# Softmax denominators of the first attention layer: joining of partial sums moved from GpSimd to TensorE, with the semaphore counts that go with it

A Trainium2 kernel in raw Bass, reviewed for correctness before it was run.

## The reference

~~~python
import numpy as np
import jax
import jax.numpy as jnp
def _softmax(x, axis=-1):
    return jax.nn.softmax(x, axis=axis)
def _gelu(x):
    return jax.nn.gelu(x, approximate=True)
def _silu(x):
    return jax.nn.silu(x)
def _sigmoid(x):
    return jax.nn.sigmoid(x)
def _layernorm(x, axis=-1, eps=1e-05):
    m = jnp.mean(x, axis=axis, keepdims=True)
    v = jnp.var(x, axis=axis, keepdims=True)
    return (x - m) / jnp.sqrt(v + eps)
def _scatter_add(tgt, idx, src, axis=0):
    return tgt.at[idx].add(src)
def _segment_sum(src, seg, n):
    return jax.ops.segment_sum(src, seg, n)
kernel_name = 'mk_seq_preln_d2_jaxref_r8_ee3305'
def setup_inputs(seed: int=0):
    np.random.seed(seed)
    _w = jnp.asarray
    def _L0_attn_setup():
        import jax, jax.numpy as jnp
        import numpy as np
        import math
        D_MODEL, N_HEADS, D_K, D_C, D_HR = (128, 8, 128, 32, 32)
        B, S = (4, 256)
        key = jax.random.key(seed)
        ks = jax.random.split(key, 17)
        def lin(k, fan_in, fan_out):
            lim = 1.0 / math.sqrt(fan_in)
            kw, kb = jax.random.split(k)
            W = jax.random.uniform(kw, (fan_in, fan_out), jnp.float32, -lim, lim)
            b = jax.random.uniform(kb, (fan_out,), jnp.float32, -lim, lim)
            return (W, b)
        W_DQ, b_DQ = lin(ks[0], D_MODEL, D_C)
        W_UQ, b_UQ = lin(ks[1], D_C, N_HEADS * D_K)
        W_DKV, b_DKV = lin(ks[2], D_MODEL, D_C)
        W_UK, b_UK = lin(ks[3], D_C, N_HEADS * D_K)
        W_UV, b_UV = lin(ks[4], D_C, N_HEADS * D_K)
        W_QR, b_QR = lin(ks[5], D_C, N_HEADS * D_HR)
        W_KR, b_KR = lin(ks[6], D_MODEL, D_HR)
        W_O, b_O = lin(ks[7], N_HEADS * D_K, D_MODEL)
        h_t = jax.random.normal(ks[8], (B, S, D_MODEL), jnp.float32)
        return {'h_t': h_t, 'W_DQ': W_DQ, 'b_DQ': b_DQ, 'W_UQ': W_UQ, 'b_UQ': b_UQ, 'W_DKV': W_DKV, 'b_DKV': b_DKV, 'W_UK': W_UK, 'b_UK': b_UK, 'W_UV': W_UV, 'b_UV': b_UV, 'W_QR': W_QR, 'b_QR': b_QR, 'W_KR': W_KR, 'b_KR': b_KR, 'W_O': W_O, 'b_O': b_O}
    _L0_attn_in = _L0_attn_setup()
    def _L0_ffn_setup():
        import jax, jax.numpy as jnp
        import numpy as np
        TOP_K = 2
        key = jax.random.key(seed)
        ks = jax.random.split(key, 6)
        B, S, D, BN, E = (32, 256, 128, 64, 8)
        return {'x': jax.random.normal(ks[0], (B, S, D), dtype=jnp.float32), 'gate_w': jax.random.normal(ks[1], (E, D), dtype=jnp.float32) * 0.02, 'down_w': jax.random.normal(ks[2], (E, BN, D), dtype=jnp.float32) * 0.02, 'down_b': jax.random.normal(ks[3], (E, BN), dtype=jnp.float32) * 0.02, 'up_w': jax.random.normal(ks[4], (E, D, BN), dtype=jnp.float32) * 0.02, 'up_b': jax.random.normal(ks[5], (E, D), dtype=jnp.float32) * 0.02}
    _L0_ffn_in = _L0_ffn_setup()
    def _L1_attn_setup():
        import jax, jax.numpy as jnp
        import numpy as np
        HEADS = 16
        DIM_HEAD = 64
        ANCHORS = 64
        DIM = 128
        INNER = HEADS * DIM_HEAD
        SCALE = DIM_HEAD ** (-0.5)
        key = jax.random.key(seed)
        ks = jax.random.split(key, 5)
        b, n = (8, 512)
        x = jax.random.normal(ks[0], (b, n, DIM), dtype=jnp.float32)
        W_emb = jax.random.normal(ks[1], (2 * INNER, DIM), dtype=jnp.float32) * DIM ** (-0.5)
        W_anchor = jax.random.normal(ks[2], (ANCHORS, DIM_HEAD), dtype=jnp.float32) * DIM_HEAD ** (-0.5)
        W_out = jax.random.normal(ks[3], (DIM, INNER), dtype=jnp.float32) * INNER ** (-0.5)
        b_out = jnp.zeros((DIM,), dtype=jnp.float32)
        return {'x': x, 'W_emb': W_emb, 'W_anchor': W_anchor, 'W_out': W_out, 'b_out': b_out}
    _L1_attn_in = _L1_attn_setup()
    def _L1_ffn_setup():
        import jax, jax.numpy as jnp
        import numpy as np
        B, S, D, M, E, K = (2, 256, 128, 176, 8, 2)
        key = jax.random.key(seed)
        k0, k1, k2, k3, k4 = jax.random.split(key, 5)
        scale = 0.02
        return {'x': jax.random.normal(k0, (B, S, D), dtype=jnp.float32), 'w_gate': jax.random.normal(k1, (D, E), dtype=jnp.float32) * scale, 'w_g': jax.random.normal(k2, (E, D, M), dtype=jnp.float32) * scale, 'w_u': jax.random.normal(k3, (E, D, M), dtype=jnp.float32) * scale, 'w_d': jax.random.normal(k4, (E, M, D), dtype=jnp.float32) * scale}
    _L1_ffn_in = _L1_ffn_setup()
    _d = {'L0_attn_h_t': _L0_attn_in['h_t'], 'L0_attn_W_DQ': _L0_attn_in['W_DQ'], 'L0_attn_b_DQ': _L0_attn_in['b_DQ'], 'L0_attn_W_UQ': _L0_attn_in['W_UQ'], 'L0_attn_b_UQ': _L0_attn_in['b_UQ'], 'L0_attn_W_DKV': _L0_attn_in['W_DKV'], 'L0_attn_b_DKV': _L0_attn_in['b_DKV'], 'L0_attn_W_UK': _L0_attn_in['W_UK'], 'L0_attn_b_UK': _L0_attn_in['b_UK'], 'L0_attn_W_UV': _L0_attn_in['W_UV'], 'L0_attn_b_UV': _L0_attn_in['b_UV'], 'L0_attn_W_QR': _L0_attn_in['W_QR'], 'L0_attn_b_QR': _L0_attn_in['b_QR'], 'L0_attn_W_KR': _L0_attn_in['W_KR'], 'L0_attn_b_KR': _L0_attn_in['b_KR'], 'L0_attn_W_O': _L0_attn_in['W_O'], 'L0_attn_b_O': _L0_attn_in['b_O'], 'L0_ffn_gate_w': _L0_ffn_in['gate_w'], 'L0_ffn_down_w': _L0_ffn_in['down_w'], 'L0_ffn_down_b': _L0_ffn_in['down_b'], 'L0_ffn_up_w': _L0_ffn_in['up_w'], 'L0_ffn_up_b': _L0_ffn_in['up_b'], 'L1_attn_W_emb': _L1_attn_in['W_emb'], 'L1_attn_W_anchor': _L1_attn_in['W_anchor'], 'L1_attn_W_out': _L1_attn_in['W_out'], 'L1_attn_b_out': _L1_attn_in['b_out'], 'L1_ffn_w_gate': _L1_ffn_in['w_gate'], 'L1_ffn_w_g': _L1_ffn_in['w_g'], 'L1_ffn_w_u': _L1_ffn_in['w_u'], 'L1_ffn_w_d': _L1_ffn_in['w_d']}
    _x0 = _d['L0_attn_h_t']
    _d['L0_attn_h_t'] = jax.random.normal(jax.random.fold_in(jax.random.key(seed), 1), (1, 2048, 128), dtype=_x0.dtype)
    del _x0
    return _d
def reference(L0_attn_h_t, L0_attn_W_DQ, L0_attn_b_DQ, L0_attn_W_UQ, L0_attn_b_UQ, L0_attn_W_DKV, L0_attn_b_DKV, L0_attn_W_UK, L0_attn_b_UK, L0_attn_W_UV, L0_attn_b_UV, L0_attn_W_QR, L0_attn_b_QR, L0_attn_W_KR, L0_attn_b_KR, L0_attn_W_O, L0_attn_b_O, L0_ffn_gate_w, L0_ffn_down_w, L0_ffn_down_b, L0_ffn_up_w, L0_ffn_up_b, L1_attn_W_emb, L1_attn_W_anchor, L1_attn_W_out, L1_attn_b_out, L1_ffn_w_gate, L1_ffn_w_g, L1_ffn_w_u, L1_ffn_w_d):
    def _L0_attn_ref(h_t, W_DQ, b_DQ, W_UQ, b_UQ, W_DKV, b_DKV, W_UK, b_UK, W_UV, b_UV, W_QR, b_QR, W_KR, b_KR, W_O, b_O):
        import jax, jax.numpy as jnp
        import numpy as np
        import math
        D_MODEL, N_HEADS, D_K, D_C, D_HR = (128, 8, 128, 32, 32)
        B, S = (4, 256)
        b, s, _ = h_t.shape
        c_q = h_t @ W_DQ + b_DQ
        c_kv = h_t @ W_DKV + b_DKV
        q_c = (c_q @ W_UQ + b_UQ).reshape(b, s, N_HEADS, D_K).transpose(0, 2, 1, 3)
        k_c = (c_kv @ W_UK + b_UK).reshape(b, s, N_HEADS, D_K).transpose(0, 2, 1, 3)
        v_c = (c_kv @ W_UV + b_UV).reshape(b, s, N_HEADS, D_K).transpose(0, 2, 1, 3)
        q_r = (c_q @ W_QR + b_QR).reshape(b, s, N_HEADS, D_HR).transpose(0, 2, 1, 3)
        k_r = (h_t @ W_KR + b_KR)[:, None, :, :]
        k_r = jnp.broadcast_to(k_r, (b, N_HEADS, s, D_HR))
        q = jnp.concatenate([q_c, q_r], axis=-1)
        k = jnp.concatenate([k_c, k_r], axis=-1)
        scale = 1.0 / math.sqrt(D_K + D_HR)
        scores = jnp.einsum('bhsd,bhtd->bhst', q, k) * scale
        attn = jax.nn.softmax(scores, axis=-1)
        o = jnp.einsum('bhst,bhtd->bhsd', attn, v_c)
        o = o.transpose(0, 2, 1, 3).reshape(b, s, N_HEADS * D_K)
        return o @ W_O + b_O
    def _L0_ffn_ref(x, gate_w, down_w, down_b, up_w, up_b):
        import jax, jax.numpy as jnp
        import numpy as np
        TOP_K = 2
        pooled = x.mean(axis=1)
        gate = jax.nn.softmax(pooled @ gate_w.T, axis=-1)
        top_w, top_i = jax.lax.top_k(gate, TOP_K)
        top_w = top_w / (top_w.sum(axis=-1, keepdims=True) + 1e-08)
        Wd = down_w[top_i]
        bd = down_b[top_i]
        Wu = up_w[top_i]
        bu = up_b[top_i]
        h = jax.nn.gelu(jnp.einsum('bsd,bkcd->bksc', x, Wd) + bd[:, :, None, :], approximate=False)
        h = h * top_w[:, :, None, None]
        out = jnp.einsum('bksc,bkdc->bsd', h, Wu)
        out = out + (top_w[:, :, None] * bu).sum(axis=1)[:, None, :]
        return out
    def _L1_attn_ref(x, W_emb, W_anchor, W_out, b_out):
        import jax, jax.numpy as jnp
        import numpy as np
        HEADS = 16
        DIM_HEAD = 64
        ANCHORS = 64
        DIM = 128
        INNER = HEADS * DIM_HEAD
        SCALE = DIM_HEAD ** (-0.5)
        b, n, _ = x.shape
        emb = x @ W_emb.T
        qk, v = jnp.split(emb, 2, axis=-1)
        qk = qk.reshape(b, n, HEADS, DIM_HEAD).transpose(0, 2, 1, 3)
        v = v.reshape(b, n, HEADS, DIM_HEAD).transpose(0, 2, 1, 3)
        anchor_B = qk @ W_anchor.T * SCALE
        attn = jax.nn.softmax(anchor_B, axis=-1)
        s = jnp.sum(attn, axis=-2)
        recip = s ** (-1.0)
        recip = jnp.where(jnp.isinf(recip), 0.0, recip)
        out = jnp.einsum('bhna,bhnd->bhad', attn, v)
        out = recip[..., None] * out
        out = jnp.einsum('bhna,bhad->bhnd', attn, out)
        out = out.transpose(0, 2, 1, 3).reshape(b, n, INNER)
        return out @ W_out.T + b_out
    def _L1_ffn_ref(x, w_gate, w_g, w_u, w_d):
        import jax, jax.numpy as jnp
        import numpy as np
        B, S, D, M, E, K = (2, 256, 128, 176, 8, 2)
        scores = x @ w_gate
        topk_scores, topk_idx = jax.lax.top_k(scores, K)
        topk_probs = jax.nn.softmax(topk_scores, axis=-1)
        gating = jnp.sum(jax.nn.one_hot(topk_idx, E, dtype=topk_probs.dtype) * topk_probs[..., None], axis=-2)
        hidden = jax.nn.silu(jnp.einsum('bsd,edm->ebsm', x, w_g)) * jnp.einsum('bsd,edm->ebsm', x, w_u)
        expert_out = jnp.einsum('ebsm,emd->ebsd', hidden, w_d)
        y = jnp.einsum('bse,ebsd->bsd', gating, expert_out)
        return y
    x = L0_attn_h_t
    x = x + _L0_attn_ref(_layernorm(x, axis=-1), L0_attn_W_DQ, L0_attn_b_DQ, L0_attn_W_UQ, L0_attn_b_UQ, L0_attn_W_DKV, L0_attn_b_DKV, L0_attn_W_UK, L0_attn_b_UK, L0_attn_W_UV, L0_attn_b_UV, L0_attn_W_QR, L0_attn_b_QR, L0_attn_W_KR, L0_attn_b_KR, L0_attn_W_O, L0_attn_b_O)
    x = x + _L0_ffn_ref(_layernorm(x, axis=-1), L0_ffn_gate_w, L0_ffn_down_w, L0_ffn_down_b, L0_ffn_up_w, L0_ffn_up_b)
    x = x + _L1_attn_ref(_layernorm(x, axis=-1), L1_attn_W_emb, L1_attn_W_anchor, L1_attn_W_out, L1_attn_b_out)
    x = x + _L1_ffn_ref(_layernorm(x, axis=-1), L1_ffn_w_gate, L1_ffn_w_g, L1_ffn_w_u, L1_ffn_w_d)
    return x
_drawn_inputs = setup_inputs
def setup_inputs(seed=0):
    import zlib
    import numpy as np
    out = dict(_drawn_inputs(seed))
    spreads = {'L1_attn_b_out': (0.0, 0.1)}
    factors = {'L0_attn_W_DQ': 8.0,
     'L0_attn_b_DQ': 8.0,
     'L0_attn_W_UQ': 8.0,
     'L0_attn_b_UQ': 8.0,
     'L0_attn_W_DKV': 8.0,
     'L0_attn_b_DKV': 2.761,
     'L0_attn_W_UK': 8.0,
     'L0_attn_b_UK': 8.0,
     'L0_attn_W_QR': 8.0,
     'L0_attn_b_QR': 8.0,
     'L0_attn_W_KR': 8.0,
     'L0_attn_b_KR': 8.0,
     'L0_ffn_gate_w': 2.871,
     'L0_ffn_down_w': 4.33,
     'L0_ffn_down_b': 8.0,
     'L0_ffn_up_w': 4.204,
     'L0_ffn_up_b': 2.973,
     'L1_attn_W_anchor': 8.0,
     'L1_ffn_w_gate': 8.0,
     'L1_ffn_w_g': 8.0,
     'L1_ffn_w_u': 8.0,
     'L1_ffn_w_d': 8.0}
    for name, (base, spread) in spreads.items():
        noise = np.random.default_rng([zlib.crc32(name.encode()), seed]).standard_normal(out[name].shape)
        drawn = base * np.exp(spread * noise) if base else spread * noise
        out[name] = jnp.asarray(drawn.astype(out[name].dtype))
    for name, factor in factors.items():
        out[name] = (out[name] * factor).astype(out[name].dtype)
    return out
~~~

## The kernel before

This version passed the check below.

Parts that the change does not touch are left out, as marked.

~~~python
from contextlib import ExitStack
import concourse.bass as bass
from concourse import mybir
ALU = mybir.AluOpType
ACT = mybir.ActivationFunctionType
AX = mybir.AxisListType
F32 = mybir.dt.float32
F32R = mybir.dt.float32r
U32 = mybir.dt.uint32
P = 128
BLK = 512
TPB = BLK // P
EPS = 1e-5
def build_kernel(nc, d, out):
    S, D = d["L0_attn_h_t"].shape[1:]
    NT = S // P
    NB = S // BLK
    C = d["L0_attn_W_DQ"].shape[1]
    H = d["L0_attn_W_QR"].shape[1] // C
    DK = d["L0_attn_W_UQ"].shape[1] // H
    C1 = C + 1
    KW = 2 * C
    SCALE = float(DK + C) ** -0.5
    assert D == P and DK == P and NT == 16 and H == 8 and C == 32
    ctx = ExitStack()
    with ctx:
        def sb(name, shape, dt=F32):
            return ctx.enter_context(nc.sbuf_tensor(name, shape, dt))
        def sem(name):
            return ctx.enter_context(nc.semaphore(name))
        ps = ctx.enter_context(nc.psum_tensor("ps", [P, 8, BLK], F32))
        X = sb("X", [P, NT, D])
# ... lines 33 to 35 left out
        E = d["L0_ffn_gate_w"].shape[0]
        BN = d["L0_ffn_down_w"].shape[1]
        A = d["L1_attn_W_anchor"].shape[0]
        H1 = d["L1_attn_W_out"].shape[1] // A
        HP = H1 // 2
        M1 = d["L1_ffn_w_g"].shape[2]
        CH = E * M1 // P
        NS = NB * CH
        assert E == 8 and 2 * BN == P and 2 * A == P and E * M1 == CH * P
        gate0 = sb("gate0", [E, D])
        with nc.sbuf_tensor("prb2", [P, H1, A], F32) as prb2:
# ... lines 47 to 69 left out
        with nc.sbuf_tensor("gT", [P, S], F32R) as gT:
# ... lines 71 to 74 left out
        def sb(name, shape, dt=F32, stack=prep):
            return stack.enter_context(nc.sbuf_tensor(name, shape, dt))
# ... lines 77 to 93 left out
        def sb(name, shape, dt=F32):
            return ctx.enter_context(nc.sbuf_tensor(name, shape, dt))
# ... lines 96 to 119 left out
        def sb(name, shape, dt=F32, stack=attn):
            return stack.enter_context(nc.sbuf_tensor(name, shape, dt))
        SH, ONE0, ONE1 = 3 * C, 3 * C + 1, 3 * C + 3
        KBUF = 3
        rest = sb("rest", [P, 467])
        wa_hi = sb("wa_hi", [P, H, P], F32R)
        wa_lo = sb("wa_lo", [P, H, P], F32R)
        kcol = sb("kcol", [P, H])
        kcol_m = sb("kcol_m", [P, H])
        unit = sb("unit", [P, 8])
        kk = sb("kk", [P, S], F32R)
        key = sb("key", [P, KBUF, S], F32R)
        q_rows = sb("q_rows", [P, NB, BLK], F32R)
        q_cols = sb("q_cols", [P, NB, BLK], F32R)
        val = sb("val", [P, NT, C])
        proj = sb("proj", [P, H, D])
        ones_v = sb("ones_v", [P, C])
        mean_v = sb("mean_v", [P, 1])
        nmx = sb("nmx", [P, 2, TPB], F32R)
        E_SH, E_ONE, M_KEY, M_CQ, M_KK, B_CQ, B_CQM = range(7)
        ld_x = [sem(f"ld_x{b}") for b in range(NB)]
        ld_k, ld_p, ld_u, ld_q, ld_w = sem("ld_k"), sem("ld_p"), sem("ld_u"), sem("ld_q"), sem("ld_w")
        N_LD_K, N_LD_P, N_LD_U, N_LD_Q, N_LD_W = 3, 7, 4, 4, 5
        N_ONES, N_CONST = 16, 18
        s_const, s_zero, s_unit = sem("s_const"), sem("s_zero"), sem("s_unit")
        s_st, s_mv, s_ve, s_rstd, s_hn = sem("s_st"), sem("s_mv"), sem("s_ve"), sem("s_rstd"), sem("s_hn")
        s_hT_ps, s_hT = sem("s_hT_ps"), sem("s_hT")
        s_wT_ps, s_wT, s_place = sem("s_wT_ps"), sem("s_wT"), sem("s_place")
        s_a_ps, s_wah, s_wal, s_kb_ps, s_kb = sem("s_a_ps"), sem("s_wah"), sem("s_wal"), sem("s_kb_ps"), sem("s_kb")
        s_bias, s_bkm = sem("s_bias"), sem("s_bkm")
        s_kk_ps, s_cq_ps, s_val_ps = sem("s_kk_ps"), sem("s_cq_ps"), sem("s_val_ps")
        s_kkh, s_cqh, s_kk, s_cq, s_val, s_qcol = (sem(n) for n in ("s_kkh", "s_cqh", "s_kk", "s_cq", "s_val", "s_qcol"))
        s_g_ps, s_g, s_b_ps, s_gb, s_gbias = sem("s_g_ps"), sem("s_g"), sem("s_b_ps"), sem("s_gb"), sem("s_gbias")
        RING = NT
        CPB = NT // 2
        NBLK = H * NB
        NCHUNK = NBLK * CPB
        NG = P // C
        NW = NT // (2 * NG)
        LATE = 2
        MANY = NBLK - 2
        LEAD = CPB + 2
        KLEAD = NB
        U = 7
        A_BANK = (4, 2)
        KB_AT = H * C1
        prob = sb("prob", [P, RING, BLK])
        part = sb("part", [P, 2, NG, BLK])
        den_sb = sb("den_sb", [P, BLK])
        den = sb("den", [P, 2, TPB])
        mx = sb("mx", [P, 2, TPB, 4])
        u_sb = sb("u_sb", [P, 2, BLK])
        rden = sb("rden", [P, 2, TPB])
        s_aside = sem("s_aside")
        s_kps, s_kh, s_key = sem("s_kps"), sem("s_kh"), sem("s_key")
        s_mps, s_mrd, s_sel = sem("s_mps"), sem("s_mrd"), sem("s_nmx")
        s_shift = sem("s_shift")
        s_sc, s_exp, s_pv, s_sum = sem("s_sc"), sem("s_exp"), sem("s_pv"), sem("s_sum")
        s_late = sem("s_late")
        def begun(n):
            return 2 if n == 0 else 4 * n + 2 if n < NBLK - 1 else 4 * n
        def joined(n):
            return 4 * n + 5
        s_usb, s_ops, s_rden, s_acc = sem("s_usb"), sem("s_ops"), sem("s_rden"), sem("s_acc")
        s_ones, s_densb, s_dend = sem("s_ones"), sem("s_densb"), sem("s_dend")
        s_den_ps = sem("s_den_ps")
        SUMS_AT, OUT_AT = 1, 6
        BANK, BEFORE, holds = {}, {}, {}
        def place_item(item, bank):
            BANK[item], BEFORE[item], holds[bank] = bank, holds.get(bank), item
        turn = 0
        for x in range(2 * LEAD):
            place_item(("rows", x), 3 + x % 4)
        for n in range(NBLK):
            todo = []
            for slot in range(CPB):
                lin = CPB * n + slot + LEAD
                if lin < NCHUNK:
                    todo += [("rows", 2 * lin), ("rows", 2 * lin + 1)]
                if slot == 0 and n + KLEAD < NBLK:
                    todo += [("keys", n + KLEAD)] + ([("queries", n + 2)] if n < 2 else [])
                if slot == 5 and n == 0:
                    todo += [("folded", 0), ("folded", 1)]
                if slot == SUMS_AT and 2 <= n < NBLK - 1:
                    todo.append(("sums", n - 2))
                if slot == OUT_AT and 2 <= n < NBLK - 1:
                    todo.append(("out", n - 2))
            for item in todo:
                place_item(item, 3 + turn % 4)
                turn += 1
        for item, bank in ((("sums", NBLK - 3), 4), (("out", NBLK - 3), 6), (("sums", NBLK - 2), 5), (("norm", 0), 3),
                           (("out", NBLK - 2), 5), (("sums", NBLK - 1), 6), (("norm", 1), 4), (("out", NBLK - 1), 5)):
            place_item(item, bank)
        attn.close()
        late = ctx.enter_context(ExitStack())
        def sb(name, shape, dt=F32):
            return late.enter_context(nc.sbuf_tensor(name, shape, dt))
        hT_hi = sb("hT_hi", [P, S], F32R)
        hT_lo = sb("hT_lo", [P, S], F32R)
        w_hi = [sb(f"w_hi{n}", [P, E * M1], F32R) for n in range(3)]
        with ExitStack() as over:
            w_lo = [over.enter_context(nc.sbuf_tensor(f"w_lo{n}", [P, E * M1], F32R)) for n in range(3)]
# ... lines 222 to 240 left out
        def layernorm(tag, wait_x, whole, by_scalar=NB, signals=None, first=0):
            names = ("st", "mv", "ve", "rstd", "hn", "ps", "hT", "lo") + (("nmr", "hns") if by_scalar < NB else ())
            s = signals or {n: sem(f"s_{tag}_{n}") for n in names}
            def normed(eng, b):
                if b < by_scalar:
                    eng.wait_ge(s["hn"], TPB * (first + b + 1))
                else:
                    eng.wait_ge(s["hns"], TPB * (b - by_scalar + 1))
            def on_vector_stats(dve, b):
# ... lines 250 to 259 left out
            def on_gpsimd(pool, b):
                pool.wait_ge(s["mv"], TPB * (first + b + 1))
                if b >= 2:
                    normed(pool, b - 2)
                pool.tensor_scalar(vare[:, b % 2, :], mv[:, b % 2, :, 1], EPS, None, ALU.add).then_inc(s["ve"], 1)
                pool.wait_ge(s["ve"], first + b + 1)
                pool.tensor_tensor(rstd[:, b % 2, :], vare[:, b % 2, :], mhalf[:, :], ALU.pow).then_inc(s["rstd"], 1)
# ... lines 267 to 271 left out
            def norm(eng, b):
                if b >= by_scalar:
                    eng.wait_ge(s["nmr"], 2 * (b - by_scalar + 1))
                else:
                    eng.wait_ge(s["rstd"], first + b + 1)
                for i in range(TPB):
                    t = TPB * b + i
                    if b >= by_scalar:
                        eng.activation(hn[:, t, :], X[:, t, :], ACT.Identity, bias=nmr[:, b % 2, i:i + 1],
                                       scale=rstd[:, b % 2, i:i + 1]).then_inc(s["hns"], 1)
                    else:
                        eng.tensor_scalar(hn[:, t, :], X[:, t, :], mv[:, b % 2, i, 0:1], rstd[:, b % 2, i:i + 1],
                                          ALU.subtract, ALU.mult).then_inc(s["hn"], 1)
# ... lines 285 to 289 left out
            def on_scalar(act, b, bank):
                act.wait_ge(s["ps"], first + b + 1)
                if whole:
                    act.activation(hT[:, b, :], ps[:, bank, :], ACT.Copy, accum_out=hsum[:, b:b + 1]).then_inc(s["hT"], 1)
                else:
                    act.copy(hT_hi[:, b * BLK:(b + 1) * BLK], ps[:, bank, :]).then_inc(s["hT"], 1)
            def on_vector_lo(dve, b, bank):
                cols = slice(b * BLK, (b + 1) * BLK)
                dve.wait_ge(s["hT"], first + b + 1)
                dve.tensor_tensor(hT_lo[:, cols], ps[:, bank, :], hT_hi[:, cols].bitcast(F32), ALU.subtract).then_inc(s["lo"], 1)
            return s, on_vector_stats, on_gpsimd, norm, on_tensor, on_scalar, on_vector_lo, normed
        s_an_ps, s_an, s_up_ps, s_upx, s_wo_ps, s_wo = (sem(n) for n in ("s_an_ps", "s_an", "s_up_ps", "s_upx", "s_wo_ps", "s_wo"))
        s_wa_ps, s_wa2, s_wa_lo, s_wv_ps, s_wv = sem("s_wa_ps"), sem("s_wa2"), sem("s_wa_lo"), sem("s_wv_ps"), sem("s_wv")
# ... lines 303 to 308 left out
        V_BANK = (1, 3, 2, 3)
        s_g1, s_whi, s_wlo, s_xo = sem("s_g1"), sem("s_whi"), sem("s_wlo"), sem("s_xo")
        TOP, EXPD, IDX, OH0, OH1, CW0, CW1 = range(7)
        AT_GATE, AT_LOGIT, AT_OH, AT_POOL, AT_GB, AT_BIAS = P, P + E, P + 2 * E, P + C, 2 * P, 3 * P
        AT_TW = D + E
        s_sc1, s_d1, s_e1, s_gt_ps, s_gt, s_gtl, s_z0 = (sem(n) for n in ("s_sc1", "s_d1", "s_e1", "s_gt_ps", "s_gt", "s_gtl", "s_z0"))
        with nc.sbuf_tensor("pT", [P, HP, S], F32) as pT:
# ... lines 316 to 322 left out
        GB, GR, G_FIRST, G_LAST = 1, 6, 4, 3
        ROWS0 = GB * CH + G_FIRST
        gT_rows = sb("gT_rows", [E, (NB - GB) * BLK])
        g_rows = nc.dram_tensor("g_rows", [E, (NB - GB) * BLK], F32, kind="Internal").ap()
# ... lines 327 to 329 left out
        def by_product(n):
            return n < ROWS0 or n >= NS - G_LAST
        def pieces(c):
            first, behind = c * P, (c + 1) * P
            return [(e, max(e * M1, first) - first, min((e + 1) * M1, behind) - first)
                    for e in range(E) if e * M1 < behind and (e + 1) * M1 > first]
        def g_count(n):
# ... lines 337 to 340 left out
        DLAG = 3
        GATE_STEPS, READ_SCORES, DIFF = 11, 2, 4
        NORM_BANK, SCORE_BANK, GATE_BANK = (4, 5, 4, 7), (6, 7, 6, 7), (0, 7, 7, 7)
        SCALE1 = float(A) ** -0.5
        LAG1 = 3
        FMAX = 3.4028234663852886e38
# ... lines 347 to 354 left out
        with nc.Block() as block:
# ... lines 356 to 443 left out
            def _(act):
# ... lines 445 to 505 left out
                def sums_out(n):
                    act.wait_ge(s_ones, n + 1)
                    if n >= 1:
                        act.wait_ge(s_dend, 16 * NG * n)
                    if n < NBLK - 1:
                        act.copy(den_sb[:, 0:P], ps[:, BANK["sums", n], 0:P]).then_inc(s_densb, 1)
# ... lines 512 to 514 left out
                def exponential(n, t):
                    g = NT * n + t
                    act.wait_ge(s_sc, g + 1)
                    if g >= RING and t == 0:
                        act.wait_ge(s_pv, NW * (n - 1) + 1)
                        act.wait_ge(s_sum, begun(n - 1))
                    elif g >= RING and t == 2 * NG:
                        act.wait_ge(s_pv, NW * n)
                        act.wait_ge(s_late, 16 * (LATE * (n - 1) + 1))
                    elif g >= RING and t == 3 * NG:
                        act.wait_ge(s_late, 16 * LATE * n)
                    act.activation(prob[:, g % RING, :], ps[:, g % 3, :], ACT.Exp, scale=SCALE).then_inc(s_exp, 1)
                rows_T(0)
# ... lines 528 to 648 left out
                def gates_hi(b):
# ... lines 650 to 652 left out
                    if b < GB:
                        act.copy(gT[0:E, b * BLK:(b + 1) * BLK], ps[0:E, GATE_BANK[b], :]).then_inc(s_gt, 1)
                        return
                    if b in (GB, NB - 1):
                        act.copy(gT[0:E, b * BLK:(b + 1) * BLK], ps[0:E, GATE_BANK[b], :])
# ... lines 658 to 672 left out
                for n in range(2, NS + 2):
# ... lines 674 to 692 left out
                    if u % CH == 0 and u >= CH or u == NS - 1:
                        o = u // CH if u == NS - 1 else u // CH - 1
                        act.wait_ge(s_dn, CH * (o + 1))
                        if o >= 1:
# ... lines 697 to 699 left out
            def _(pool):
# ... lines 701 to 705 left out
                def rstd_of(b):
                    pool.wait_ge(s_mv, TPB * (b + 1))
                    if b >= 2:
                        pool.wait_ge(s_hn, TPB * (b - 1))
                    pool.tensor_scalar(vare[:, b % 2, :], mv[:, b % 2, :, 1], EPS, None, ALU.add).then_inc(s_ve, 1)
                    pool.wait_ge(s_ve, b + 1)
                    pool.tensor_tensor(rstd[:, b % 2, :], vare[:, b % 2, :], mhalf[:, :], ALU.pow).then_inc(s_rstd, 1)
# ... lines 713 to 751 left out
                                     q_rows[:, b, :].bitcast(F32).rearrange("r (i p) -> r i p", i=TPB)).then_inc(s_qcol, 1)
                    pool.wait_ge(s_qcol, b + 1)
                def add_bias(b):
                    pool.wait_ge(s_gbias, 1)
                    xb = X[:, TPB * b:TPB * (b + 1), :]
                    pool.tensor_tensor(xb, xb, g_bias[:, :].unsqueeze(1).to_broadcast([P, TPB, D]), ALU.add).then_inc(s_aside, 1)
                def spread_row(r, rows):
                    v = spread_f[r:r + rows, :, :]
                    step(pool.affine_select(out=v, in_=v, compare_op=ALU.is_equal, fill=0.0, base=0,
                                            pattern=[[-1, E], [0, M1]], channel_multiplier=1))
                columns(0)
                step(pool.memset(spread_f[:, :, :], 1.0))
                spread_row(0, 32)
                spread_row(32, E)
                step(pool.tensor_copy(spread[:, :, :], spread_f[:, :, :]))
                step(pool.tensor_tensor(half_eye[:, :], ident[:, 0:BN], ident[:, BN:P], ALU.add))
                step(pool.iota(iota8[:, :], [[1, E]], base=0, channel_multiplier=0, allow_small_or_imprecise_dtypes=True))
                add_bias(0)
                add_bias(1)
                columns(1)
                add_bias(2)
                add_bias(3)
                def tiles(n, first, count):
                    at = (NT * n + first) % RING
                    return prob[:, at:at + count, :]
                def ready(n, tile):
                    pool.wait_ge(s_exp, NT * n + tile + 1)
                def begin_sums(n, j):
                    if n >= 2 and j == 0:
                        pool.wait_ge(s_ones, n - 1)
                    ready(n, NG + 2 * j + 1)
                    pool.tensor_tensor(part[:, n % 2, 2 * j:2 * j + 2, :], tiles(n, 2 * j, 2), tiles(n, NG + 2 * j, 2), ALU.add).then_inc(s_sum, 1)
                def late_sums(n, j):
                    ready(n, NG * (j + 3) - 1)
                    if j == 0:
                        pool.wait_ge(s_sum, begun(n))
                    else:
                        pool.wait_ge(s_late, 16 * (LATE * n + j))
                    pool.dma_start(part[:, n % 2, :, :], tiles(n, NG * (j + 2), NG), accum_op=ALU.add).then_inc(s_late, 16)
                def join_parts(n):
                    pool.wait_ge(s_late, 16 * LATE * (n + 1))
                    p = part[:, n % 2, :, :]
                    pool.tensor_tensor(p[:, 0:2, :], p[:, 0:2, :], p[:, 2:4, :], ALU.add).then_inc(s_sum, 1)
                    pool.wait_ge(s_sum, joined(n) - 1)
                    pool.tensor_tensor(p[:, 0, :], p[:, 0, :], p[:, 1, :], ALU.add).then_inc(s_sum, 1)
                for n in range(NBLK):
                    begin_sums(n, 0)
                    if n < 2:
                        columns(n + 2)
                    if 1 <= n < NBLK - 1:
                        join_parts(n - 1)
                    begin_sums(n, 1)
                    if n < NBLK - 1:
                        late_sums(n, 0)
                        late_sums(n, 1)
                    if n == NBLK - 2:
                        ln0_pool(pool, 0)
                pool.memset(anchors2[:, :], 0.0).then_inc(s_aside, 1)
                ln0_pool(pool, 1)
                ln0_pool(pool, 2)
                ln0_pool(pool, 3)
                pool.wait_ge(ld_l0, 16 * N_LD_L0)
                pool.tensor_copy(gate1_hi[:, :], gate1[:, :]).then_inc(s_g1, 1)
                pool.wait_ge(s_g1, 1)
                pool.tensor_tensor(gate1_lo[:, :], gate1[:, :], gate1_hi[:, :].bitcast(F32), ALU.subtract).then_inc(s_g1, 1)
                pool.wait_ge(s_b0, 1)
                pool.wait_ge(ln0["hn"], 2 * NT)
                for b in range(NB):
                    xb = X[:, TPB * b:TPB * (b + 1), :]
                    pool.tensor_tensor(xb, xb, bias0[:, :].unsqueeze(1).to_broadcast([P, TPB, D]), ALU.add).then_inc(s_xb, 1)
                    if b >= 1:
                        ln1_pool(pool, b - 1)
                ln1_pool(pool, NB - 1)
                def half_sums(t):
                    pool.wait_ge(s_pr, t + 1)
                    if t >= 2:
                        pool.wait_ge(s_ts, t - 1)
                    pool.tensor_tensor(phalf[t % 2], prb[t % 3][:, :, 0:A // 2], prb[t % 3][:, :, A // 2:A], ALU.add).then_inc(s_half, 1)
                for t in range(NT + 1):
                    if t < NT - 1 and t != 1:
                        half_sums(t)
                    if t >= 1:
                        u = t - 1
                        pool.wait_ge(s_tr, u + 1)
                        if u >= 3:
                            pool.wait_ge(s_y_ps, u - 2)
                        pool.tensor_tensor(nrm[u % 3][:, :, :], prb[u % 3],
                                           trec[:, u % 2, :].unsqueeze(2).to_broadcast([P, H1, A]), ALU.mult).then_inc(s_nr, 1)
                        if t == 1:
                            half_sums(1)
                        if 4 <= u < 4 + NB:
                            b = u - 4
                            xb = X[:, TPB * b:TPB * (b + 1), :]
                            ln1_normed(pool, b)
                            pool.tensor_tensor(xb, xb, b_out[:, :].unsqueeze(1).to_broadcast([P, TPB, D]), ALU.add).then_inc(s_xo, 1)
                pool.wait_ge(s_nr, NT)
                pool.memset(gT[:, :].bitcast(F32), 0.0).then_inc(s_z0, 1)
# ... lines 849 to 860 left out
            def _(dve):
# ... lines 862 to 873 left out
                def latents_lo(b, bank):
                    cols = slice(b * BLK, (b + 1) * BLK)
                    dve.wait_ge(s_kkh, b + 1)
                    dve.scalar_tensor_tensor(out=kk[:, cols], in0=ps[:, bank, :], scalar=b_kk[:, 0:1], in1=kk[:, cols].bitcast(F32),
                                             op0=ALU.add, op1=ALU.subtract).then_inc(s_kk, 1)
                def queries_lo(b, bank):
                    dve.wait_ge(s_cqh, b + 1)
                    dve.scalar_tensor_tensor(out=q_rows[:, b, :], in0=ps[:, bank, :], scalar=unit[:, B_CQ:B_CQ + 1],
                                             in1=q_rows[:, b, :].bitcast(F32), op0=ALU.add, op1=ALU.subtract).then_inc(s_cq, 1)
                def absorbed_lo(m):
                    dve.wait_ge(s_wah, m + 1)
# ... lines 885 to 887 left out
                def keys_lo(e, bank):
# ... lines 889 to 891 left out
                    dve.scalar_tensor_tensor(out=part_of, in0=ps[:, bank, :], scalar=kcol[:, h:h + 1], in1=part_of.bitcast(F32),
                                             op0=ALU.add, op1=ALU.subtract).then_inc(s_key, 1)
                def chunk_max(lin):
                    n, c = lin // CPB, lin % CPB
                    if lin < LEAD:
                        at = 2 * (c // TPB)
                        dve.wait_ge(s_mps, 2 * lin + 2)
                        dve.tensor_reduce(mx[:, n % 2, c % TPB, at:at + 2], ps[:, BANK["rows", 2 * lin]:BANK["rows", 2 * lin] + 2, :], AX.X,
                                          ALU.max).then_inc(s_mrd, 2)
                        return
                    for j in range(2):
                        at = 2 * (c // TPB) + j
# ... lines 904 to 911 left out
                def key_biases(m, bank):
                    heads = slice(4 * m, 4 * (m + 1))
                    dve.wait_ge(s_kb_ps, m + 1)
                    dve.tensor_scalar(kcol[:, heads], ps[:, bank, KB_AT + 4 * m:KB_AT + 4 * (m + 1)], unit[:, E_SH:E_SH + 1], None,
                                      ALU.add).then_inc(s_kb, 1)
                    dve.wait_ge(s_kb, 2 * m + 1)
                    dve.tensor_scalar(kcol_m[:, heads], kcol[:, heads], unit[:, M_KEY:M_KEY + 1], None, ALU.mult).then_inc(s_kb, 1)
                def values():
                    dve.wait_ge(s_val_ps, 1)
                    dve.tensor_tensor(val[:, :, :], ps[:, U, :].rearrange("p (t c) -> p t c", c=C),
                                      b_v[:, :].unsqueeze(1).to_broadcast([P, NT, C]), ALU.add).then_inc(s_val, 1)
                def denominators(n):
                    if n < NBLK - 1:
                        dve.wait_ge(s_dend, 16 * NG * (n + 1))
                        dve.reciprocal(rden[:, n % 2, :], den[:, n % 2, :]).then_inc(s_rden, 1)
                    else:
                        dve.wait_ge(s_den_ps, 1)
                        dve.reciprocal(rden[:, n % 2, :], ps[:, BANK["sums", n], 0:TPB]).then_inc(s_rden, 1)
                def accumulate(n):
# ... lines 931 to 935 left out
                    for i in range(TPB):
                        xt = X[:, TPB * k + i, :]
                        last = dve.scalar_tensor_tensor(out=xt, in0=ps[:, BANK["out", n], i * P:(i + 1) * P], scalar=rden[:, n % 2, i:i + 1], in1=xt,
                                                        op0=ALU.mult, op1=ALU.add)
                    last.then_inc(s_acc, 1)
                dve.memset(qr_at[:, :, :], 0.0).then_inc(s_zero, 1)
# ... lines 942 to 967 left out
                for lin in range(2, CPB):
                    chunk_max(lin)
                    if lin == 4:
                        dve.wait_ge(s_b_ps, 1)
                        dve.wait_ge(ld_w, 16 * N_LD_W)
                        dve.tensor_tensor(g_b[:, :], ps[0:1, 1, 0:D], b_o[:, :], ALU.add).then_inc(s_gb, 1)
                minus_max(0)
                queries_lo(1, 0)
# ... lines 976 to 1014 left out
                dve.wait_ge(ln0["hT"], NB + 3)
                dve.tensor_reduce(hsum[:, NB:NB + 1], hsum[:, 0:NB - 1], AX.X, ALU.add).then_inc(s_pooled, 1)
                ln0_norm(dve, 3)
                dve.wait_ge(s_pool_ps, 1)
                dve.wait_ge(s_pooled, 1)
                dve.tensor_tensor(pooled[:, :], ps[:, 0, AT_POOL:AT_POOL + 1], hsum[:, NB:NB + 1], ALU.add).then_inc(s_pooled, 1)
                done = [0]
                def step(ins):
# ... lines 1023 to 1050 left out
                def stream0(b):
                    dve.wait_ge(s_y0_ps, b + 1)
                    dve.wait_ge(s_xb, b + 1)
                    xb = X[:, TPB * b:TPB * (b + 1), :]
                    dve.tensor_tensor(xb, ps[:, 4, :].rearrange("p (i n) -> p i n", i=TPB), xb, ALU.add).then_inc(s_x2, 1)
                    ln1_stats(dve, b)
                anchors_lo(0)
# ... lines 1058 to 1067 left out
                for t in range(NT + 1):
# ... lines 1069 to 1079 left out
                    if t >= 1:
# ... lines 1081 to 1084 left out
                        else:
                            dve.wait_ge(s_pr, u + 1)
                            summed = prb[u % 3]
                        dve.tensor_reduce(tsum[:, u % 2, :], summed, AX.X, ALU.add).then_inc(s_ts, 1)
                        dve.wait_ge(s_ts, u + 1)
                        if u >= 2:
# ... lines 1091 to 1097 left out
                dve.wait_ge(s_pT, HP * NT)
                dve.tensor_reduce(asum[:, 0, :], apart[:, :, :], AX.X, ALU.add).then_inc(s_as, 1)
                dve.wait_ge(s_as, 1)
                dve.reciprocal(asum[:, 1, :], asum[:, 0, :]).then_inc(s_as, 1)
# ... lines 1102 to 1111 left out
                def stream(b):
                    dve.wait_ge(s_o1_ps, b + 1)
                    dve.wait_ge(s_xo, b + 1)
                    xb = X[:, TPB * b:TPB * (b + 1), :]
                    dve.tensor_tensor(xb, ps[:, 2 + b % 2, :].rearrange("p (i n) -> p i n", i=TPB), xb, ALU.add).then_inc(s_x3, 1)
                    ln2_stats(dve, b)
                io = iota8[:, :].unsqueeze(1).to_broadcast([P, TPB, E])
# ... lines 1119 to 1132 left out
                def gate_weights(b):
# ... lines 1134 to 1138 left out
                    for k, sign in ((0, -0.5), (1, 0.5)):
                        dve.tensor_scalar(pd[:, b % 2, 2 + k, :], pd[:, b % 2, 1, :], sign, 0.5, ALU.mult, ALU.add).then_inc(s_d1, 1)
                    dve.wait_ge(s_d1, first + 8)
                    for k in range(2):
                        dve.tensor_tensor(eq[:, 2 + k, :, :], eq[:, k, :, :], pd[:, b % 2, 2 + k, :].unsqueeze(2).to_broadcast([P, TPB, E]),
                                          ALU.mult).then_inc(s_d1, 1)
                    dve.wait_ge(s_d1, first + 10)
                    dve.tensor_tensor(gw[:, b, :, :], eq[:, 2, :, :], eq[:, 3, :, :], ALU.add).then_inc(s_d1, 1)
                def gates_lo(b):
                    if b == 2:
# ... lines 1149 to 1166 left out
                for n in range(NS):
# ... lines 1168 to 1173 left out
                    if by_product(n):
                        dve.wait_ge(s_bp, sum(by_product(x) for x in range(n + 1)))
                        gates_of = ps[:, 4 + n % 2, :]
                    else:
                        dve.wait_ge(ld_gall[n % GR], g_count(n))
                        gates_of = g_all[:, n % GR, :]
# ... lines 1180 to 1198 left out
                    if n % CH == 8 and n > CH or n == NS - 1:
                        o = n // CH if n == NS - 1 else n // CH - 1
                        dve.wait_ge(s_yt_ps, o + 1)
                        xb = X[:, TPB * o:TPB * (o + 1), :]
                        dve.tensor_tensor(xb, ps[:, 7, :].rearrange("p (i n) -> p i n", i=TPB), xb, ALU.add).then_inc(s_x4, 1)
            @block.tensor
            def _(pe):
# ... lines 1206 to 1221 left out
                def values(t):
                    return pe.matmul(ps[:, U, t * C:(t + 1) * C], hT[:, t // TPB, t % TPB * P:(t % TPB + 1) * P], w_kk[:, 0:C],
                                     start=True, stop=True)
                def absorbed(m):
# ... lines 1226 to 1234 left out
                def folded():
                    for h in range(H):
                        for j in range(NG):
                            last = pe.matmul(ps[C * j:C * (j + 1), BANK["folded", h // 4], (h % 4) * D:(h % 4 + 1) * D], uvT[:, h, 0:C],
                                             w_o[:, h, :], start=True, stop=True)
# ... lines 1240 to 1273 left out
                        pe.wait_ge(s_mrd, x + 1)
                    elif kind == "keys":
                        pe.wait_ge(s_key, x + 1)
                    elif kind == "queries":
                        pe.wait_ge(s_cq, x + 1)
                    elif kind == "folded":
                        pe.wait_ge(s_g, x + 1)
                    elif kind == "norm":
                        pe.wait_ge(ln0["hT"], NB + x + 1)
                    elif kind == "sums":
                        pe.wait_ge(s_densb, x + 1)
                    elif kind == "out":
                        pe.wait_ge(s_acc, x + 1)
                def output(n):
                    bank_read(("out", n))
                    pe.wait_ge(s_usb, n + 1)
                    if n == 0:
                        pe.wait_ge(s_g, 2)
                    for i in range(TPB):
                        last = pe.matmul(ps[:, BANK["out", n], i * P:(i + 1) * P], u_sb[:, n % 2, i * P:(i + 1) * P], proj[:, n // NB, :],
                                         start=True, stop=True)
                    last.then_inc(s_ops, 1)
                def weighted(n, w):
                    if w == 0 and n >= 1:
                        pe.wait_ge(s_usb, n)
                    if w == 0 and n == 0:
                        pe.wait_ge(s_val, 1)
                    weigh(n, range(2 * NG * w, 2 * NG * (w + 1)))
                def weigh(n, tiles):
                    pe.wait_ge(s_exp, NT * n + tiles[-1] + 1)
                    for t in tiles:
                        x = t % NG
                        last = pe.matmul(ps[C * x:C * (x + 1), U, :], val[:, t, :], prob[:, (NT * n + t) % RING, :], start=(t < NG), stop=(t >= NT - NG))
                    if tiles[-1] % (2 * NG) == 2 * NG - 1:
                        last.then_inc(s_pv, 1)
                def totals(n):
                    if n == 0:
                        pe.wait_ge(s_const, N_CONST)
                    bank_read(("sums", n))
                    if n < MANY:
                        pe.wait_ge(s_sum, joined(n))
                        parts = 1
                    else:
                        pe.wait_ge(s_late, 16 * LATE * (n + 1))
                        parts = NG
                    for g in range(parts):
                        for x in range(NG):
                            last = pe.matmul(ps[C * x:C * (x + 1), BANK["sums", n], 0:P], ones_v[:, :], part[:, n % 2, g, x * P:(x + 1) * P],
                                             start=(g == 0), stop=(g == parts - 1))
                    last.then_inc(s_ones, 1)
                def last_totals(g):
                    n = NBLK - 1
                    if g == 2:
                        bank_read(("sums", n))
                    pe.wait_ge(s_exp, NT * n + NG * (g + 1))
                    for x in range(NG):
                        last = pe.matmul(ps[C * x:C * (x + 1), BANK["sums", n], :], ones_v[:, :], prob[:, (NT * n + NG * g + x) % RING, :],
                                         start=(g == 2), stop=(g == NG - 1))
                    if g == NG - 1:
                        last.then_inc(s_ones, 1)
                def first_totals():
                    n = NBLK - 1
                    pe.wait_ge(s_sum, begun(n))
                    for g in range(NG):
                        pe.matmul(ps[C * g:C * (g + 1), BANK["sums", n], :], ones_v[:, :], part[:, n % 2, g, :], start=False, stop=False)
                def last_denominators():
                    pe.wait_ge(s_densb, NBLK)
                    for i in range(TPB):
                        last = pe.matmul(ps[:, BANK["sums", NBLK - 1], i:i + 1], den_sb[:, i * P:(i + 1) * P], mean_v[:, :], start=True, stop=True)
                    last.then_inc(s_den_ps, 1)
                pe.wait_ge(s_const, 2)
                spin(14, U)
                rows_T(0)
                pe.wait_ge(ld_k, 16 * N_LD_K)
                pe.wait_ge(s_zero, 2)
                pe.wait_ge(s_hT, 1)
                latents(0, 0)
                rows_T(1)
                pe.wait_ge(ld_u, 16 * N_LD_U)
                weights_T(0, uq)
                weights_T(1, uk)
                pe.wait_ge(s_hT, 2)
                latents(1, U)
                queries(0, 3)
                rows_T(2)
                pe.wait_ge(s_wT, 2)
                pe.wait_ge(s_place, 1)
                pe.wait_ge(ld_q, 16 * N_LD_Q)
# ... lines 1362 to 1417 left out
                for n in range(NBLK):
                    for slot in range(CPB):
# ... lines 1420 to 1450 left out
                        if n == NBLK - 1:
# ... lines 1452 to 1457 left out
                            elif slot == 7:
# ... lines 1459 to 1461 left out
                                ln0_pe(pe, 1, 4)
                                weigh(n, range(2 * NG, 3 * NG))
                                first_totals()
                last_totals(3)
                weigh(NBLK - 1, range(3 * NG, NT))
                pe.wait_ge(s_exp, NT * NBLK)
                pe.wait_ge(ld_l1a, 16 * N_LD_L1A)
# ... lines 1469 to 1626 left out
                for h in range(H1):
                    if h % 8 == 0:
                        pe.wait_ge(s_yT0 if h == 0 else s_yT, 1)
                    half = slice((h % 2) * A, (h % 2 + 1) * A)
                    hp = h // 2
# ... lines 1632 to 1759 left out
_INS = ['L0_attn_h_t', 'L0_attn_W_DQ', 'L0_attn_b_DQ', 'L0_attn_W_UQ', 'L0_attn_b_UQ', 'L0_attn_W_DKV',
# ... lines 1761 to 1764 left out
_OUTS = [((1, 2048, 128), 'float32')]
def kernel(**inputs):
# ... lines 1767 to 1772 left out
    for name in _INS:
        a = _np.ascontiguousarray(inputs[name])
        arrays[f"in_{name}_dram"] = a
        tensors[name] = nc.dram_tensor(f"in_{name}_dram", a.shape, _mybir.dt.from_np(a.dtype), kind="ExternalInput").ap()
    outs = []
    for i, (shape, dtype) in enumerate(_OUTS):
        dt = _mybir.dt.from_np(_np.dtype(dtype))
        outs.append(nc.dram_tensor(f"out_{i}_dram", shape, dt, kind="ExternalOutput").ap())
# ... lines 1781 to 1785 left out
~~~

## The change

For each of the 32 blocks (8 heads by 4 query blocks) but the last, the exponentials are folded into four partial sums. Two GpSimd adds cover tiles 0 to 7, and two accumulating DMAs add tiles 8 to 15 (not in the last block). Previously GpSimd folded the four partials into one before TensorE summed over partitions with `ones_v`. Now TensorE reads all four partials in one PSUM accumulation group for every block, as it already did for the last blocks, so `join_parts`, `joined` and `MANY` go away and `begun(n)` becomes two increments per block.

~~~diff
--- before.py
+++ after.py
@@ -156,9 +156,8 @@
         NCHUNK = NBLK * CPB
         NG = P // C
         NW = NT // (2 * NG)
         LATE = 2
-        MANY = NBLK - 2
         LEAD = CPB + 2
         KLEAD = NB
         U = 7
         A_BANK = (4, 2)
@@ -176,11 +175,9 @@
         s_shift = sem("s_shift")
         s_sc, s_exp, s_pv, s_sum = sem("s_sc"), sem("s_exp"), sem("s_pv"), sem("s_sum")
         s_late = sem("s_late")
         def begun(n):
-            return 2 if n == 0 else 4 * n + 2 if n < NBLK - 1 else 4 * n
-        def joined(n):
-            return 4 * n + 5
+            return 2 * (n + 1)
         s_usb, s_ops, s_rden, s_acc = sem("s_usb"), sem("s_ops"), sem("s_rden"), sem("s_acc")
         s_ones, s_densb, s_dend = sem("s_ones"), sem("s_densb"), sem("s_dend")
         s_den_ps = sem("s_den_ps")
         SUMS_AT, OUT_AT = 1, 6
@@ -787,20 +784,12 @@
                         pool.wait_ge(s_sum, begun(n))
                     else:
                         pool.wait_ge(s_late, 16 * (LATE * n + j))
                     pool.dma_start(part[:, n % 2, :, :], tiles(n, NG * (j + 2), NG), accum_op=ALU.add).then_inc(s_late, 16)
-                def join_parts(n):
-                    pool.wait_ge(s_late, 16 * LATE * (n + 1))
-                    p = part[:, n % 2, :, :]
-                    pool.tensor_tensor(p[:, 0:2, :], p[:, 0:2, :], p[:, 2:4, :], ALU.add).then_inc(s_sum, 1)
-                    pool.wait_ge(s_sum, joined(n) - 1)
-                    pool.tensor_tensor(p[:, 0, :], p[:, 0, :], p[:, 1, :], ALU.add).then_inc(s_sum, 1)
                 for n in range(NBLK):
                     begin_sums(n, 0)
                     if n < 2:
                         columns(n + 2)
-                    if 1 <= n < NBLK - 1:
-                        join_parts(n - 1)
                     begin_sums(n, 1)
                     if n < NBLK - 1:
                         late_sums(n, 0)
                         late_sums(n, 1)
@@ -1309,18 +1298,13 @@
                 def totals(n):
                     if n == 0:
                         pe.wait_ge(s_const, N_CONST)
                     bank_read(("sums", n))
-                    if n < MANY:
-                        pe.wait_ge(s_sum, joined(n))
-                        parts = 1
-                    else:
-                        pe.wait_ge(s_late, 16 * LATE * (n + 1))
-                        parts = NG
-                    for g in range(parts):
+                    pe.wait_ge(s_late, 16 * LATE * (n + 1))
+                    for g in range(NG):
                         for x in range(NG):
                             last = pe.matmul(ps[C * x:C * (x + 1), BANK["sums", n], 0:P], ones_v[:, :], part[:, n % 2, g, x * P:(x + 1) * P],
-                                             start=(g == 0), stop=(g == parts - 1))
+                                             start=(g == 0), stop=(g == NG - 1))
                     last.then_inc(s_ones, 1)
                 def last_totals(g):
                     n = NBLK - 1
                     if g == 2:
~~~

## The check

The check is the build for the chip, then a run in the instruction-level simulator with its race detector on. The run must end, and the outputs must be finite and agree with the reference within bounds. The ways it can end:

A. it passes
B. a data race: two accesses to the same memory (SBUF, PSUM or DRAM) that nothing orders, a PSUM bank conflict among them
C. a semaphore race: a wait that different increments can meet, or an increment or clear that is not ordered with a wait and can change what the wait sees
D. deadlock or hang: instructions wait on each other for ever, whether the build finds the cycle, the simulator stops, or the run times out
E. NaN or inf turns up in an output or on the way
F. wrong values: finite, but they differ from the reference by more than the check allows
G. a read of memory that was never written or still holds another tile's data, or an access out of bounds
H. the build refuses the kernel: no space, an operand or instruction that the hardware rules do not allow, or a check of the builder such as low-precision accumulation
I. the chip stops the program with an error

## The review, before the run

Sizes: NB = 4, NBLK = 32, NT = RING = 16, NG = 4, NW = 2, LATE = 2.

**s_sum.** Only `begin_sums` increments it now, twice per block, all on GpSimd in order. `begun(n) = 2 * (n + 1)` is exact for every n, including the last (64). Its visible users are `exponential` at t == 0, `late_sums(n, 0)` and `first_totals`; all agree. Safe.

**PSUM group in `totals`.** Each x writes its own 32-partition quadrant, with start at g == 0 and stop at g == 3. This is the path that block 30, the only block of `totals` at or above `MANY`, already used. Shapes are [128,32] by [128,128] into [32,128], all fp32. The sum is the same up to rounding. Safe.

**Reuse of `part`.** `begin_sums(n, 0)` keeps `pool.wait_ge(s_ones, n - 1)`, so `totals(n-2)` has finished reading the slot. `late_sums(n, 0)` waits for both adds of its block, and `late_sums(n, 1)` waits for `late_sums(n, 0)`. Safe, provided that each s_late wait means what it says.

**Deadlock.** From GpSimd only the waits and the two additions of `join_parts`, with their s_sum increments, were removed. `totals(n)` needs s_late at 32(n+1), which reaches 992 at n = 30, exactly 31 blocks of two DMAs. No new cycle.

**s_late: least trust.** Every accumulating DMA of every block adds 16 to this one semaphore. Previously `join_parts(n - 1)` made GpSimd execute `pool.wait_ge(s_late, 16 * LATE * (n + 1))` for the previous block before `late_sums(n, 0)` could be issued. At most one DMA on s_late was therefore in flight. That wait also ordered the semaphore, and it is gone.

The question is what else orders the issue of `late_sums(n, 0)` after completion of `late_sums(n-1, 1)`. Take n = 1.

- `late_sums(1, 0)` waits for `ready(1, 11)`, that is s_exp >= 28, and for s_sum >= 4.
- On ScalarE, exp(1, 8) waits only for s_late >= 16, the first DMA of block 0. The wait for s_late >= 32 comes at t == 3*NG = 12, one tile after the tile that releases `late_sums(1, 0)`.
- `begin_sums(1, *)` waits on s_exp only. For later n, the s_ones wait proves `totals(n-2)`, hence s_late >= 32(n-1). That is block n-2, not block n-1.
- `totals(n-1)`, the PE wait that would cover it, comes in slot 1 of block n+1.

So `late_sums(0, 1)` and `late_sums(1, 0)` may both be in flight, and each adds 16 to a semaphore standing at 16. The wait for 32 in exp(1, 12) can be met by either, or by a mixture. The PE wait in `totals(0)` has the same ambiguity. The pattern recurs at each block boundary up to n = 30.

The Trainium skill's DMA page (DMA: Bandwidth & Descriptors) describes this hazard. Two DMAs in flight on one semaphore let an intermediate wait pass before the earlier one has landed, and sharing a queue does not order completions.

If the wait passes early, exp(1, 12) to exp(1, 15) overwrite prob tiles 12 to 15 while the block 0 DMA still reads them, or PE reads unfinished partials.

The wait for 16(2n+1) inside `late_sums(n, 1)` is unambiguous, since it needs every increment issued so far. It comes after the second DMA has been issued, so it cannot repair the wait at 32n.

In time, about twelve 512-wide activations separate the two DMAs, so simulated values may well be right. The race detector judges ordering. Elsewhere the kernel gives overlapping loads separate semaphores (`ld_x[b]`, `ld_gall[n % GR]`) and serialises s_dend groups. A pass would require the detector to treat completions on one GpSimd queue as ordered.

**Numerics, bounds, initialisation.** No new buffer, index or dtype. A leftover use of `MANY` or `joined` in unseen lines is unlikely.

Chances: A 19%, B 7%, C 69%, D 1%, E 0.5%, F 1.5%, G 0.5%, H 1%, I 0.5%.

Forecast: C.

## The result

The version failed with a semaphore race.

~~~text
SemaphoreRace: Pool (I-2662) increments semaphore 158:s_late from 32 to 48 and is not ordered after Activation (I-587)'s wait for it >= 32, which can be met by Pool (I-2652) (incremented it to 32) and also by this update: on hardware the wait may pass after either.
~~~

## The repair

A later version passed the same check. Against the failing version:

~~~diff
--- before.py
+++ after.py
@@ -776,19 +776,19 @@
                 def begin_sums(n, j):
                     if n >= 2 and j == 0:
                         pool.wait_ge(s_ones, n - 1)
                     ready(n, NG + 2 * j + 1)
                     pool.tensor_tensor(part[:, n % 2, 2 * j:2 * j + 2, :], tiles(n, 2 * j, 2), tiles(n, NG + 2 * j, 2), ALU.add).then_inc(s_sum, 1)
                 def late_sums(n, j):
                     ready(n, NG * (j + 3) - 1)
                     if j == 0:
                         pool.wait_ge(s_sum, begun(n))
-                    else:
+                    if LATE * n + j > 0:
                         pool.wait_ge(s_late, 16 * (LATE * n + j))
                     pool.dma_start(part[:, n % 2, :, :], tiles(n, NG * (j + 2), NG), accum_op=ALU.add).then_inc(s_late, 16)
                 for n in range(NBLK):
                     begin_sums(n, 0)
                     if n < 2:
                         columns(n + 2)
                     begin_sums(n, 1)
                     if n < NBLK - 1:
                         late_sums(n, 0)
~~~

## Why

`s_late` is one semaphore for every accumulating DMA of every block, and each DMA adds 16. In code order GpSimd issues `late_sums(0, 0)` (0 to 16), `late_sums(0, 1)` (16 to 32) and `late_sums(1, 0)` (32 to 48). By these counts the message's I-2652 is `late_sums(0, 1)` and I-2662 is `late_sums(1, 0)`.

In the printed lines, the ScalarE wait for 32 is `act.wait_ge(s_late, 16 * LATE * n)` in `exponential`, at n = 1 and t = `3 * NG` = 12. It is meant to say that both DMAs of block 0 have finished, so that prob tiles 12 to 15 may be overwritten.

Before the change, GpSimd ran `join_parts(n - 1)` ahead of `late_sums(n, 0)`. Its first line waited for `16 * LATE` times its argument plus one, which is 32 at trip n = 1. The third DMA was therefore issued only when the semaphore already stood at 32. The change deleted `join_parts`, and that wait went with the additions.

What remained in front of `late_sums(1, 0)` does not replace it:
- `ready(1, 11)` needs `s_exp` at 28. The newest `s_late` wait behind that count is the one in exp(1, 8), for 16.
- `begun(1)` needs `s_sum` at 4, which comes from GpSimd additions that wait for no `s_late` count above 16.
- The `16 * (LATE * n + j)` wait stood under `else`, so only j = 1 made it.

exp(1, 12) and `late_sums(1, 0)` both follow exp(1, 11), and nothing in the printed lines orders one against the other. With two DMAs in flight, increments of the third can count toward the wait for 32. That is the message: the wait "can be met by Pool (I-2652) (incremented it to 32) and also by this update".

The same gap opens at n = 1 to 30, where `late_sums(n, 0)` raises the semaphore from 32n and exp(n, 12) waits for 32n. From n = 2 the `s_ones` wait in `begin_sums` covers `totals(n-2)`, which proves only 32(n-1). The PE wait `16 * LATE * (n + 1)` in `totals` has the same weakness by this reasoning for n up to 29, the last block whose count a later DMA can raise. The tool names only the ScalarE wait.

The repair is one line: `else:` becomes `if LATE * n + j > 0:`. At n = 1, j = 0 GpSimd now waits for 16 * 2 = 32 before issuing the DMA, the value `join_parts(0)` used to require. For j = 1 the wait is what it was, and the very first DMA still has none.

This does not place the increment to 48 after ScalarE's wait. It makes that increment impossible before 32 has been reached, so the update can no longer satisfy a wait for 32 on behalf of an unfinished DMA. At most one DMA on `s_late` is in flight again, so this cures the fault rather than silencing the check. GpSimd waits here only for DMAs it issued earlier in its own order, so no cycle arises, and the repaired version passed. The four-part summation in `totals` and the new `begun` were not touched, so they were not the cause.

The evidence does not settle whether the failing version would have given wrong numbers in simulation. The tie of I-587 to exp(1, 12) rests on the printed waits and their counts.

## On a chip

It can do harm on a chip: the Trainium skill's page "DMA: Bandwidth & Descriptors" says that up to 16 engines finish a DMA independently, and that with two DMAs in flight on one semaphore a wait was seen to pass before the earlier data had landed. By the code, exp(n, 12) to exp(n, 15) could then overwrite prob tiles that the previous block's DMA still reads, or `totals` could read unfinished partials, which would spoil the denominators. Whether the two DMAs really overlap in this kernel's timing is not shown by any run.

## The review in hindsight

The review forecast C and named the semaphore, the two DMAs and the wait that the tool then reported. The deciding step was to ask what `join_parts` did besides adding: "That wait also ordered the semaphore, and it is gone." It then checked each remaining wait before `late_sums(1, 0)` with numbers (`s_exp` 28, `s_sum` 4, `s_late` only 16 by way of exp(1, 8)) and found that none reached 32.

One weak spot did not affect the forecast. "about twelve 512-wide activations separate the two DMAs, so simulated values may well be right" was not weighed against the transfer. Four prob tiles of 512 fp32 on 128 partitions are 1 MiB, which the DMA page puts at several microseconds even for a plain load from HBM. The gap was therefore not shown to be a clear margin.

## What to carry to other kernels

When a change deletes a computation, list the waits that leave with it and find what each one ordered beyond that computation's own operands. For a semaphore shared by successive DMAs, check that each DMA is issued only after the count has reached everything issued before it, wherever some engine waits for that intermediate count. Otherwise a later DMA's increments can satisfy the wait. Two remedies to consider are a wait before the issue for everything issued so far on that semaphore, as in the repair here, or one semaphore per in-flight buffer, as the DMA page advises; with the second, check the reuse of each semaphore in the same way.
